# A change to a kernel

A Trainium2 kernel in Tile. Each change is traced through the code before it is run; then its result is given, and at the end why.

## The inputs

From the reference program:

~~~python
kernel_name = 'mk_adj_preln_d4_adj_256_d86bb6'
~~~

The reference program's inputs, by name, type and shape:

~~~text
x: float32 [128, 64, 256]
adj: float32 [64, 64]
L0_gnn_W1: float32 [512, 256]
L0_gnn_b1: float32 [512]
L0_gnn_g1: float32 [512]
L0_gnn_be1: float32 [512]
L0_gnn_W2: float32 [256, 512]
L0_gnn_b2: float32 [256]
L0_gnn_g2: float32 [256]
L0_gnn_be2: float32 [256]
L1_gnn_Wg0: float32 [256, 256]
L1_gnn_bg0: float32 [256]
L1_gnn_Wg1: float32 [256, 256]
L1_gnn_bg1: float32 [256]
L1_gnn_Wih: float32 [4, 1024, 256]
L1_gnn_Whh: float32 [4, 1024, 256]
L1_gnn_bih: float32 [4, 1024]
L1_gnn_bhh: float32 [4, 1024]
L2_gnn_Wqkv: float32 [256, 768]
L2_gnn_Wo: float32 [256, 256]
L3_gnn_W: float32 [256, 768]
~~~

## The kernel

This version passes the check below. Parts that the changes do not touch are left out, as marked.

~~~python
from contextlib import ExitStack
import concourse.bass as bass
import concourse.tile as tile
from concourse import mybir
from concourse.masks import make_identity
from concourse._compat import with_exitstack
F32 = mybir.dt.float32
AF = mybir.ActivationFunctionType
OP = mybir.AluOpType
AX = mybir.AxisListType
P = 128
EPS = 1e-5
# ... lines 13 to 36 left out
):
    nc = tc.nc
    B, T, D = x.shape
    H0 = w1t.shape[1]
    KD = D // P
    KH = H0 // P
    G = 4 * D
    KG = G // P
    SKIP = wih_t.shape[0]
    HEADS = 4
    HD = D // HEADS
    CH = 512
    NJ = CH // P
    NB = CH // T
    NCH = B * T // CH
    SUP = 2
    Q = P // 32
    assert 2 * T == P and D == 2 * P and HD * 2 == P and NCH % SUP == 0
    xr = x.rearrange("b t d -> (b t) d").rearrange("(c j p) d -> c p j d", j=NJ, p=P)
    outr = out.rearrange("b t d -> (b t) d").rearrange("(c j p) d -> c p j d", j=NJ, p=P)
    const = ctx.enter_context(tc.tile_pool(name="const", bufs=1))
    res = ctx.enter_context(tc.tile_pool(name="res", bufs=1))
    small = ctx.enter_context(tc.tile_pool(name="small", bufs=4))
    def pool(name, bufs, side="left"):
        stack = ExitStack()
        return stack.enter_context(tc.tile_pool(name=name, bufs=bufs, side=side,
                                                reuse_waits="tile")), stack.close
    psum = []
    def banks_of(stage, **tags):
        if psum:
            psum.pop()[2]()
        stack = ExitStack()
        psum.append((stack.enter_context(tc.tile_pool(name=stage, bufs=1, space=bass.MemoryType.PSUM,
                                                      reuse_waits="tile")), tags, stack.close))
    def bank(name, tag="ps"):
        return psum[0][0].tile([P, CH], F32, tag=tag, name=name, bufs=psum[0][1][tag])
# ... lines 73 to 77 left out
    def rsqrt(dst, src, eps):
        nc.gpsimd.tensor_scalar(dst, src, eps, None, op0=OP.add)
        nc.gpsimd.tensor_tensor(dst, dst, mhalf[:, : dst.shape[1]], OP.pow)
# ... lines 81 to 85 left out
    mask2 = const.tile([P, T], F32, name="mask2")
    mask3 = const.tile([P, 2 * T], F32, name="mask3")
    bn1_sb = const.tile([P, 3, KH], F32, name="bn1_sb")
    bn2_sb = const.tile([P, 3, KD], F32, name="bn2_sb")
    def degrees(setup, others):
# ... lines 91 to 94 left out
        nc.vector.tensor_reduce(deg, once, AX.X, OP.add)
# ... lines 96 to 98 left out
    def normalized(setup, an, dinv):
        rows = setup.tile([P, P], F32, name="rows")
        nc.vector.tensor_scalar(rows, an, dinv, None, op0=OP.mult)
        pt = bank("pt_ahat")
        nc.tensor.transpose(pt[:, :P], rows, ident)
        return pt
    def masks(setup):
# ... lines 106 to 110 left out
        for e in range(2):
            r = slice(e * T, (e + 1) * T)
            nc.vector.tensor_copy(mask2[r, :], causal[r, r])
            for i in range(2):
                nc.vector.tensor_scalar(mask3[r, i * T : (i + 1) * T], adj_bd[r, r], 0.0, NEG,
                                        op0=OP.is_equal, op1=OP.mult)
    def keep_busy(n, name):
        ps = bank(f"idle_{name}")
        for i in range(n):
            nc.tensor.transpose(ps[:, :P], ident, ident)
    def ln_stats(src, name, tiles=range(NJ)):
# ... lines 122 to 124 left out
        for i, j in enumerate(tiles):
            nc.vector.bn_stats(st[:, i, :], src[:, j, :])
# ... lines 127 to 130 left out
    def ln_moments(src, name, tiles):
# ... lines 132 to 134 left out
        for i, j in enumerate(tiles):
            nc.vector.bn_stats(st[:, i, :], src[:, j, :])
# ... lines 137 to 141 left out
    def ln_apply(dst, src, mv, rstd, name, tiles=range(NJ), by_pool=False):
# ... lines 143 to 149 left out
        for i, j in enumerate(tiles):
            nc.scalar.activation(dst[:, j, :], src[:, j, :], AF.Relu, bias=nmr[:, i : i + 1],
                                 scale=rstd[:, i : i + 1])
    def apply_halves(dst, src, stats, name):
# ... lines 154 to 156 left out
        for j in range(NJ):
            nc.scalar.activation(dst[:, j, :], src[:, j, :], AF.Relu, bias=nmr[:, j : j + 1],
# ... lines 159 to 161 left out
    def half(r):
        return slice(r * T, (r + 1) * T)
    def aggregate(src, mat, name):
        banks = [bank(f"agg{e}_{name}").rearrange("p (k j t) -> p k j t", j=NJ, t=T) for e in range(2)]
        for j in range(NJ):
            for k in range(KD):
                for i in range(2):
                    for e in range(2):
                        f = slice(k * P + i * T, k * P + (i + 1) * T)
                        nc.tensor.matmul(banks[e][half(i), k, j, :], src[half(e), j, f],
                                         mat[half(e), half(e)], start=True, stop=True)
        return [ps.rearrange("p k j t -> p (k j) t") for ps in banks]
    def to_channels(dst, src, name):
        for k in range(KD):
            ps = bank(f"tc{k}_{name}")
            pv = ps.rearrange("p (a r h n) -> p h r a n", a=Q, r=2, h=2)
            for j in range(NJ):
                nc.tensor.transpose(pv[:, j // 2, j % 2], src[:, j, k * P : (k + 1) * P], ident)
# ... lines 180 to 183 left out
    def to_tokens(src, name):
        banks = [bank(f"at{h}_{name}") for h in range(NJ // 2)]
        for j in range(NJ):
            for k in range(KD):
                f = j % 2 * D + k * P
                nc.tensor.transpose(banks[j // 2][:, f : f + P], src(k, j), ident)
        return banks
    dram = ctx.enter_context(tc.tile_pool(name="dram", bufs=4, space=bass.MemoryType.DRAM))
    def put(mid, name, tag="far", bufs=12):
        far = dram.tile([P, Q, CH * KD // Q], F32, tag=tag, name=f"far_{name}", bufs=bufs)
        nc.sync.dma_start(far, mid)
        return far
    def get(dst, far):
        src = far.rearrange("(a t) b n -> b t a n", a=Q)
        for b in range(Q):
            nc.sync.dma_start(dst[b * 32 : (b + 1) * 32], src[b])
    def reorder(dst, far, pairs):
        for i in range(2):
            for e in range(2):
                q = 2 * i + e if pairs else 2 * e + i
                v = far.rearrange("(x y n) (z r) d -> x y n z (r d)", x=2, y=2, r=2)
# ... lines 205 to 214 left out
    def add_squares(dst, base, src):
        for h in range(2):
            q = slice(h * Q // 2, (h + 1) * Q // 2)
            def part(a):
                return a.rearrange("p j (k q c) -> p q (j k) c", k=KD, q=Q)[:, q]
            nc.vector.tensor_add(part(dst), part(base), src[:, q].rearrange("p q (n c) -> p q n c", c=32))
    def bn_steps(stats, bn, pool, name, biased):
        n = stats.shape[1]
# ... lines 223 to 225 left out
        for m in range(n):
# ... lines 227 to 235 left out
            if not biased:
                nc.vector.scalar_tensor_tensor(sh[:, one], bn[:, 0, one], sc[:, one], sh[:, one],
                                               op0=OP.mult, op1=OP.add)
            yield sc, sh
    def differences(engine, dst, b11, b12, b21, b22, third=None):
# ... lines 241 to 245 left out
    GATES = (0, 2, 3, 1)
# ... lines 247 to 272 left out
    def apply0(c, *tiles):
# ... lines 274 to 278 left out
        for j in tiles:
            nc.scalar.activation(hs[c][:, j, :], xts[c][:, j, :], AF.Relu, bias=nmr[:, j : j + 1],
                                 scale=rstd[:, j : j + 1])
    def aggregate0(c, by_both=True):
        aggs[c] = l0.tile([P, KD, CH], F32, tag="agg", name=f"agg_{c}")
        dst = aggs[c].rearrange("p k (j e t) -> p e (k j) t", e=2, t=T)
        for e, ps in enumerate(aggregate(hs.pop(c), ahat_t, f"a{c}")):
# ... lines 286 to 297 left out
    def block1(c, m, agg):
        ps = bank(f"z1_{c}_{m}")
# ... lines 300 to 303 left out
    class Seven1:
        def __init__(self, c):
            self.c, self.banks = c, {}
            agg = aggs.pop(c)
            b = {(k, j): agg[:, k, halves2[j]] for k in range(KD) for j in range(2)}
            t = l0b.tile([P, KH, CH], F32, tag="h1", name=f"t1_{c}").rearrange("p k n -> p (k n)")
            n = CH // 2
            self.z = t[:, 4 * n : 6 * n]
            t = [t[:, i * n : (i + 1) * n] for i in range(4)]
            self.sums = differences(nc.gpsimd, t, b[0, 0], b[0, 1], b[1, 0], b[1, 1])
            self.at = {1: b[0, 0], 2: b[1, 0], 3: b[1, 1], 4: t[3], 5: t[0], 6: t[1], 7: t[2]}
        def product(self, kind, tag):
            first = tag not in self.banks
            if first:
                self.banks[tag] = bank(f"{tag}1_{self.c}")
            for i in range(2):
                if kind in (1, 2, 4):
                    m, k = {1: (0, 0), 2: (0, 1), 4: (1, 1)}[kind]
                    w = w1_sb[:, k, (2 * m + i) * P : (2 * m + i + 1) * P]
                else:
                    w = w1_sums[:, {5: 0, 6: 1, 7: 2, 3: 3}[kind], i * P : (i + 1) * P]
                nc.tensor.matmul(self.banks[tag][:, i * CH // 2 : (i + 1) * CH // 2], w, self.at[kind],
                                 start=first and not i, stop=True, skip_group_check=True)
        def part(self, m, j):
# ... lines 328 to 330 left out
        def copy(self, m, j, tag):
            nc.scalar.copy(self.part(m, j), self.ps(tag))
        def add(self, m, j, tag):
            nc.vector.tensor_add(self.part(m, j), self.part(m, j), self.ps(tag))
        def c11(self):
            nc.gpsimd.tensor_tensor(self.part(0, 0), self.part(0, 0),
                                    self.z.rearrange("p (i n) -> p i n", i=2), OP.add)
    def relu2(c, k):
        nc.scalar.activation(h1[c][:, k, :], z1[c][k], AF.Relu, bias=sh1[:, k : k + 1],
                             scale=sc1[:, k : k + 1])
    def product2(chunks, by_block):
        banks = {(c, m): bank(f"z2_{c}_{m}") for c in chunks for m in range(KD)}
# ... lines 343 to 353 left out
    class Seven2:
        def __init__(self, c):
            self.c, self.banks = c, {}
            self.b = {(k, j): a[:, :, halves2[j]] for k, a in enumerate(z1whole[c]) for j in range(2)}
        def relu(self, *ks):
            for k in ks:
                one = slice(k, k + 1)
                nc.scalar.activation(z1[self.c][k], z1[self.c][k], AF.Relu, bias=sh1[:, one],
                                     scale=sc1[:, one])
        def begin(self):
# ... lines 364 to 367 left out
            self.at = {1: b[0, 0], 2: b[1, 0], 3: b[1, 1], 4: t[3], 5: t[0], 6: t[1], 7: t[2]}
        def product(self, kind, tag):
            first = tag not in self.banks
            if first:
                self.banks[tag] = bank(f"{tag}2_{self.c}")[:, : CH // 2]
            for k in range(KH // 2):
                if kind in (1, 2, 4):
                    m, i = {1: (0, 0), 2: (0, 1), 4: (1, 1)}[kind]
                    w = w2_sb[:, i * KH // 2 + k, m * P : (m + 1) * P]
                else:
                    w = w2_sums[:, {5: 0, 6: 1, 7: 2, 3: 3}[kind], k, :]
                right = self.at[kind] if hasattr(self, "at") else self.b[{1: (0, 0), 2: (1, 0)}[kind]]
                nc.tensor.matmul(self.banks[tag], w, right[:, k, :], start=first and not k, stop=True,
                                 skip_group_check=True)
        def part(self, m, j):
            return z2[self.c][:, m, halves2[j]]
        def copy(self, m, j, tag):
            nc.scalar.copy(self.part(m, j), self.banks[tag])
        def add(self, m, j, tag):
            nc.vector.tensor_add(self.part(m, j), self.part(m, j), self.banks[tag])
        def stats(self, m):
            nc.vector.bn_stats(st2[:, m, self.c, :], z2[self.c][:, m, :])
    with tc.manual_schedule(engines={mybir.EngineType.PE, mybir.EngineType.DVE,
                                     mybir.EngineType.Activation, mybir.EngineType.Pool,
                                     mybir.EngineType.SP}):
        for e in range(2):
            r = slice(e * T, (e + 1) * T)
# ... lines 395 to 406 left out
        nc.vector.tensor_scalar(others, ident, -1.0, 1.0, op0=OP.mult, op1=OP.add)
# ... lines 408 to 450 left out
    def sums_of(dst, a):
        return [lambda d=d, u=u, v=v, op=op: nc.gpsimd.tensor_tensor(dst[:, d], u, v, op)
                for d, u, v, op in ((0, a[:, 0, 1], a[:, 1, 1], OP.add),
# ... lines 454 to 456 left out
    with tc.manual_schedule(engines={mybir.EngineType.PE, mybir.EngineType.DVE,
# ... lines 458 to 462 left out
        for _ in range(NJ):
# ... lines 464 to 484 left out
        for c in range(2, NCH - 1):
# ... lines 486 to 491 left out
            a.product(2, "Z")
# ... lines 493 to 495 left out
            if z:
                z.product(7, "X")
                z.add(1, 1, "X")
# ... lines 499 to 501 left out
            a.product(1, "X")
# ... lines 503 to 507 left out
            a.product(5, "Y")
# ... lines 509 to 512 left out
            if z:
                z.product(4, "X")
# ... lines 515 to 521 left out
            a.product(6, "X")
            a.copy(0, 1, "X")
            apply0(c + 2, 3)
            a.product(3, "Y")
            a.add(0, 1, "Y")
# ... lines 527 to 529 left out
        for m in range(KH):
            if not m:
                a.product(7, "X")
                a.add(1, 1, "X")
                stats1(c - 1, 0, 1)
            if m == 1:
                a.product(4, "X")
# ... lines 537 to 554 left out
    with tc.manual_schedule(engines={mybir.EngineType.PE}):
        banks = product2([0, 1], True)
# ... lines 557 to 570 left out
        def weight_transposes(blocks):
            for f in blocks:
                ps = bank(f"wt_{f}")
# ... lines 574 to 577 left out
        products_far = dram.tile([P, KD, 2 * D], F32, tag="wqv", name="wqv_far", bufs=1)
        def weight_products():
            products_sb = stage.tile([P, 16, P], F32, tag="ws", name="ws_p", bufs=2)[:, : 4 * KD]
            products_sb = products_sb.rearrange("p (k c) f -> p k (c f)", k=KD)
            products = [products_sb[:, :, i * D : (i + 1) * D] for i in range(2)]
            for m in range(KD):
                ps = bank(f"c1_{m}")
# ... lines 585 to 588 left out
            for a in range(KD):
                for dst, lhs, rhs in ((products[0], 0, wt[:, KD : 2 * KD, :]),
                                      (products[1], 2 * KD, wo_sb)):
                    ps = bank(f"wp_{a}_{lhs}")
# ... lines 593 to 596 left out
            nc.scalar.dma_start(products_far, products_sb)
            ps = bank("c2")
            for k in range(KD):
                nc.tensor.matmul(ps[:, :D], c1[:, k, :], wg1_st[:, k, :], start=(k == 0),
                                 stop=(k == KD - 1))
            return ps
        def weight_sums(p, q):
            w = stage.tile([P, 16, P], F32, tag="ws", name=f"ws_{p}_{q}", bufs=2)
            for i, src in enumerate((wih_t, whh_t)):
                nc.sync.dma_start(
                    w[:, 8 * i : 8 * i + 4, :].rearrange("p (k c) f -> p k (c f)", k=KD),
                    src[p - 1].rearrange("(k p) f -> p k f", p=P)[:, :, q * D : (q + 1) * D])
            yield
            v = w.rearrange("p (i b) f -> p i b f", i=2)
# ... lines 611 to 619 stand in the diff
    tc.no_sync_barrier()
    with tc.manual_schedule(engines={mybir.EngineType.PE, mybir.EngineType.DVE,
                                     mybir.EngineType.Activation, mybir.EngineType.Pool}):
        sevens = {c: Seven2(c) for c in range(2, NCH - 1)}
        sevens[2].relu(2, 3, 0, 1)
        for c in range(2, NCH - 1):
            a, b, z = sevens[c], sevens.get(c + 1), sevens.get(c - 1)
            weights = weight_sums(*wanted.pop(0)) if wanted else None
            if weights:
                next(weights)
            a.product(2, "Z")
            if c == 2:
                a.begin()
                for f in a.sums:
# ... lines 634 to 638 left out
            if z:
                z.product(7, "X")
                z.add(1, 1, "X")
            if b:
                b.relu(1)
            a.product(1, "X")
# ... lines 645 to 647 left out
            a.product(5, "Y")
# ... lines 649 to 651 left out
            a.add(0, 0, "Z")
# ... lines 653 to 655 left out
            if z:
                z.product(4, "X")
# ... lines 658 to 664 left out
            a.product(6, "X")
# ... lines 666 to 674 left out
            a.product(3, "Y")
            a.add(0, 1, "Y")
# ... lines 677 to 682 left out
        a.product(7, "X")
        a.add(1, 1, "X")
        a.stats(0)
        weight_transposes(range(2, 3 * KD))
        a.product(4, "X")
# ... lines 688 to 692 left out
        banks = product2([c], False)
# ... lines 694 to 703 left out
    w1, close_w1 = pool("w1", 1)
    l1, close_l1 = pool("l1", 2)
    l1r, close_l1r = pool("l1r", 2, "right")
    wg0_sb = w1.tile([P, KD, D], F32, name="wg0_sb")
    wg1_sb = w1.tile([P, KD, D], F32, name="wg1_sb")
    nc.sync.dma_start(wg0_sb, wg0.rearrange("(k p) f -> p k f", p=P))
    nc.sync.dma_start(wg1_sb, wg1.rearrange("(k p) f -> p k f", p=P))
    bias = const.tile([P, SKIP, KG], F32, name="bias")
    bias2 = const.tile([P, SKIP, KG], F32, name="bias2")
    nc.sync.dma_start(bias, bih)
    nc.sync.dma_start(bias2, bhh)
    wih1 = w1.tile([P, 3, 7, P], F32, name="wih1")
    def load_single():
        rest = l1.tile([P, KD, CH], F32, tag="cell", name="wih1_rest", bufs=1)[:, 0, : 3 * P]
        rest = rest.rearrange("p (g f) -> p g f", g=3)
        for g, q in enumerate(GATES[:3]):
            raw = wih_t[0].rearrange("(k p) (q f) -> p k q f", p=P, f=D)[:, :, q]
            nc.sync.dma_start(wih1[:, g, 0], raw[:, 0, :P])
            nc.sync.dma_start(rest[:, g], raw[:, 0, P:])
            nc.sync.dma_start(wih1[:, g, 1:3], raw[:, 1].rearrange("p (c f) -> p c f", c=KD))
        yield
        w = wih1.rearrange("p g s f -> p s g f")
        for dst, a, b, op in ((3, rest, w[:, 2], OP.add), (4, w[:, 3], w[:, 0], OP.subtract),
                              (5, w[:, 0], rest, OP.subtract), (6, w[:, 1], w[:, 4], OP.subtract)):
            nc.gpsimd.tensor_tensor(w[:, dst], a, b, op)
        yield
    coming = [(p, q) for _ in range(NCH // SUP) for p in range(2, SKIP + 1) for q in GATES]
    wsets = {}
# ... lines 732 to 738 stand in the diff
        one = slice(m, m + 1)
        if c == 0 and not m or c == 1:
            nc.scalar.activation(y[:, m, :], z2[c][:, m, :], AF.Identity, bias=sh2[:, one],
                                 scale=sc2[:, one])
        else:
            nc.vector.tensor_scalar(y[:, m, :], z2[c][:, m, :], sc2[:, one], sh2[:, one],
                                    op0=OP.mult, op1=OP.add)
    def conv_tile(c):
        t = l1.tile([P, KD * CH], F32, tag="cv", name=f"cv_{c}", bufs=2)
        return t.rearrange("p (k n) -> p k n", k=KD), t.rearrange("p (j d) -> p j d", d=D)
    def by_batch(agg):
        return agg.rearrange("p k (j e t) -> p e (k j) t", e=2, t=T)
    def product_v(c, agg):
        banks = [bank(f"v1_{c}_{m}") for m in range(KD)]
# ... lines 753 to 762 left out
    def product_u(c, v):
        banks = [bank(f"u1_{c}_{t}").rearrange("p (j d) -> p j d", d=D) for t in range(NJ // 2)]
# ... lines 765 to 769 left out
    def biased(u, banks):
        for t, ps in enumerate(banks):
# ... lines 772 to 776 left out
    def first_convolutions(c):
# ... lines 778 to 782 left out
        banks = to_tokens(lambda k, j: y[:, k, j * P : (j + 1) * P], f"b{c}")
# ... lines 784 to 786 left out
        for i, ps in enumerate(banks):
# ... lines 788 to 792 left out
        for i, part in enumerate(parts):
            ln_apply(h, xs[c], *stats[i], f"b{c}{i}", part)
            yield
        for e, ps in enumerate(aggregate(h, adjt_bd, f"b{c}")):
# ... lines 797 to 806 left out
        for e, ps in enumerate(aggregate(h, adjt_bd, f"c{c}")):
            to_hT(c, e, ps)
        yield
    def convolutions(c):
# ... lines 811 to 818 left out
        far = put(mid, f"y{c}")
        dst = y.rearrange("p k (q n) -> p (k q) n", q=2)
        get(dst, far)
# ... lines 822 to 829 left out
        banks = aggregate(h, adjt_bd, f"b{c}")
        yield
        for e, ps in enumerate(banks):
            nc.vector.tensor_copy(by_batch(y)[:, e], ps)
        yield
        banks = product_v(c, y)
        yield
        bounded(y, banks)
        yield
        banks = product_u(c, y)
        yield
        biased(h, banks)
        yield
        banks = aggregate(h, adjt_bd, f"c{c}")
        yield
# ... lines 845 to 851 stand in the diff
        inner = nb // 2 if odd else nb
        def tokens(k, s, j):
            v = hv[:, k, s : s + (nw - 1) * p + 1 : p, :]
            if odd:
                return v[:, :, j * inner : (j + 1) * inner]
            return v[:, j * nw // 2 : (j + 1) * nw // 2, :]
        return nw, nb, inner, tokens
# ... lines 859 to 871 stand in the diff
        bs = bias[:, p - 1, :]
        odd = nw % 2
        def cols(s):
            return slice(s, s + (nw - 1) * p + 1, p)
        def folded(t):
            return t.rearrange("p (a b) -> p a b", b=inner)
        def columns_of(t):
            return t.rearrange("p (j a b) -> p j a b", j=2, b=inner)
        def natural(t):
            if odd:
                return t.rearrange("p a (j b) -> p j a b", j=2)
            return t.rearrange("p (j a) b -> p j a b", j=2)
        gates = l1.tile([P, 4, KD, CH], F32, tag="gates", name=f"gates_{name}", bufs=1)
        cells = l1.tile([P, KD, CH], F32, tag="cell", name=f"cell_{name}", bufs=1)
        hn = l1.tile([P, KD, CH], F32, tag="hs", name=f"hs_{name}", bufs=1)
        hd = l1.tile([P, 4, CH // 2], F32, tag="hd", name=f"hd_{name}", bufs=1)
        def gate(q, c, part=slice(0, n)):
            return gates[:, q, c, part]
        def act(q, c, part, src):
            nc.scalar.activation(gate(q, c, part), src, AF.Tanh if q == 2 else AF.Sigmoid,
                                 bias=bs[:, q * KD + c : q * KD + c + 1])
        halves = [slice(0, m), slice(m, n)]
        every = slice(0, n)
        def new_state(s, c, part, engine=nc.vector):
            if s < p - 1:
                nc.vector.tensor_mul(hn[:, c, part], gate(3, c, part), gate(2, c, part))
            elif part == every:
                nc.vector.tensor_mul(natural(hv[:, c, cols(s), :]), columns_of(gate(3, c)),
                                     columns_of(gate(2, c)))
            else:
                j = halves.index(part)
                engine.tensor_tensor(tokens(c, s, j), folded(gate(3, c, part)),
                                     folded(gate(2, c, part)), OP.mult)
        b = {(k, j): hn[:, k, halves[j]] for k in range(KD) for j in range(2)}
# ... lines 906 to 939 stand in the diff
            def __init__(self, q, s):
                self.q, self.s = q, s
                self.banks, self.of = {}, {1: "x", 6: "x", 7: "x", 4: "x", 5: "y", 2: "z", 3: "z"}
            def psum(self, kind):
                return self.banks[self.of[kind]][:, m:n] if kind == 3 else self.banks[self.of[kind]][:, :m]
            def product(self, kind, parts="xh"):
                tag = self.of[kind]
                for part in parts:
                    first = tag not in self.banks
                    if first:
                        self.banks[tag] = bank(f"{tag}{self.q}_{name}_{self.s}", tag)
                    i = "xh".index(part)
                    nc.tensor.matmul(folded(self.psum(kind)), wsets[p, self.q][:, BLOCKS[kind][i], :],
                                     (ox[self.s] if part == "x" else oh)[kind], start=first,
                                     stop=(part == "h"), skip_group_check=True)
            def copy(self, kind):
                nc.scalar.copy(gate(self.q, kind // 5, halves[kind // 5]), self.psum(kind))
            def add(self, dst, a, kind):
                nc.vector.tensor_add(gate(self.q, *dst), gate(self.q, *a), self.psum(kind))
            def c11(self):
                self.add((0, halves[0]), (0, halves[0]), 2)
            def u4(self):
                self.add((0, halves[1]), (1, halves[1]), 6)
            def c12(self):
                self.add((0, halves[1]), (0, halves[1]), 3)
            def c22(self):
                self.add((1, halves[1]), (1, halves[1]), 7)
            def act(self, part):
                if part == 0:
                    act(self.q, 0, every, gate(self.q, 0))
                elif part == 1:
                    act(self.q, 1, halves[1], gate(self.q, 1, halves[1]))
                else:
                    act(self.q, 1, halves[0], self.psum(4))
        def each(us, *fs):
            for f in fs:
                for u in us:
                    f(u)
        def pe(kind, parts="xh"):
            return lambda u: u.product(kind, parts)
# ... lines 980 to 986 stand in the diff
            B = [Unit(q, s) for q in (1, 3)]
            if not last:
                ox[s + 1] = operands_x(p, hv, name, s + 1)
            each(A, pe(5, "h"), do("copy", 5), pe(1), do("copy", 1), pe(3, "h"), pe(6, "x"), pe(6, "h"),
                 pe(2, "h"), do("u4"), do("c11"), do("c12"))
            each(B, pe(5), do("copy", 5))
            each(A, do("act", 0), pe(7), do("c22"), do("act", 1))
            each(B[:1], pe(3), pe(2))
            each(A, pe(4), do("act", 2))
            if last:
                load_sets(2)
            nc.gpsimd.tensor_mul(gates[:, 0, :, :n], gates[:, 0, :, :n], gates[:, 2, :, :n])
            each(B[1:], pe(3), pe(2))
            each(B, pe(1), do("copy", 1))
            yield
            each(B, pe(6))
            A = [] if last else [Unit(q, s + 1) for q in (0, 2)]
            each(A, pe(5, "x"))
            def cell(c, part):
                nc.vector.tensor_mul(cells[:, c, part], cells[:, c, part], gate(1, c, part))
                nc.vector.tensor_add(cells[:, c, part], cells[:, c, part], gate(0, c, part))
                nc.scalar.activation(gate(2, c, part), cells[:, c, part], AF.Tanh)
            if last:
                each(B[:1], do("u4"), do("c11"), pe(7))
                each(B[1:], do("u4"), pe(7))
                each(B[:1], do("c22"), do("c12"), do("act", 0))
                each(B[1:], do("c22"), do("c11"), do("c12"), do("act", 0))
                cell(0, every)
            else:
                for u in B:
                    each([u], do("u4"), do("c11"), do("c12"), do("act", 0))
                cell(0, every)
                each(B, pe(7), do("c22"))
            each(B, do("act", 1))
            each(A[:1], pe(3, "x"), pe(2, "x"))
            new_state(s, 0, every)
            if not last:
                dh[0]()
            each(A[1:], pe(3, "x"), pe(2, "x"))
            each(B, pe(4))
            B[0].act(2)
            cell(1, halves[1])
            B[1].act(2)
            cell(1, halves[0])
            new_state(s, 1, halves[1])
            if not last:
                dh[1]()
            new_state(s, 1, halves[0], nc.gpsimd if follows and last else nc.vector)
            if last:
                load_sets(2)
                ending()
            else:
                dh[2]()
            yield
    def residual(c, hT):
# ... lines 1042 to 1047 left out
                    hT[:, k, :].rearrange("p (h t i j e) -> p i e j h t", h=Q // 2, i=SUP, j=NJ,
                                          e=2)[:, i, e])
        far = put(mid, f"h{c}")
        yield
        dst = hT[:, i, :].rearrange("p (q n) -> p q n", q=Q)
        get(dst, far)
        yield
        add_squares(xs[c], xs[c], dst)
        yield
    KINDS1 = {1: 0, 2: 1, 4: 2, 5: 3, 6: 4, 7: 5, 3: 6}
    def blocks(sc, hv):
        def tokens(k, j):
            if sc:
                return hv[:, k, j * T // 2 : (j + 1) * T // 2, :].rearrange("p t b -> p (t b)")
# ... lines 1062 to 1073 stand in the diff
            f()
        return t
    def single(b, name, t, ending):
        m = CH
        wide = b[0, 0].shape[1:]
        gates = l1.tile([P, 4, KD, CH], F32, tag="gates", name=f"gates_{name}", bufs=1)
        cells = l1.tile([P, KD, CH], F32, tag="cell", name=f"cell_{name}", bufs=1)
        more = l1.tile([P, KD, CH], F32, tag="hs", name=f"hs_{name}", bufs=1)
        bs = bias[:, 0, :]
        def folded(a):
            return a.rearrange("p (a b) -> p a b", b=wide[1]) if len(wide) > 1 else a
        def at(g, c, j):
            return (more if j else cells)[:, c, :m] if g == 2 else gates[:, 2 * g + j, c, :m]
        right = {1: b[0, 0], 2: b[1, 0], 3: b[1, 1]}
        ys, xs_ = [[bank(f"{n}_{name}_{g}", tag) for g, tag in enumerate(tags)]
                   for n, tags in (("y1", "yyz"), ("x1", "zxx"))]
        def ps(g, kind):
            return (ys if kind in (2, 5, 3) else xs_)[g][:, :m]
        def product(kind):
            for g in range(3):
                nc.tensor.matmul(folded(ps(g, kind)), wih1[:, g, KINDS1[kind], :], right[kind],
                                 start=kind in (2, 5, 1), stop=True, skip_group_check=True)
        def act(g, c, j, src=None):
            q = GATES[g]
            nc.scalar.activation(at(g, c, j), at(g, c, j) if src is None else src,
                                 AF.Tanh if q == 2 else AF.Sigmoid,
                                 bias=bs[:, q * KD + c : q * KD + c + 1])
        def cell(engine, c, j):
            engine.tensor_tensor(at(0, c, j), at(0, c, j), at(1, c, j), OP.mult)
        def tanh(c, j):
            nc.scalar.activation(at(0, c, j), at(0, c, j), AF.Tanh)
        def state(c, j):
            nc.vector.tensor_mul(b[c, j], folded(at(2, c, j)), folded(at(0, c, j)))
        def copy(dst, kind):
            for g in range(3):
                nc.scalar.copy(at(g, *dst), ps(g, kind))
        def add(dst, kind):
            for g in range(3):
                nc.vector.tensor_add(at(g, *dst), at(g, *dst), ps(g, kind))
        product(2)
# ... lines 1114 to 1119 left out
        product(1)
        add((0, 0), 1)
# ... lines 1122 to 1126 left out
        product(5)
        copy((1, 1), 5)
        tanh(0, 0)
        product(6)
# ... lines 1131 to 1133 left out
        product(3)
        add((0, 1), 3)
# ... lines 1136 to 1138 left out
        product(7)
        add((1, 1), 7)
# ... lines 1141 to 1147 left out
        product(4)
        act(0, 1, 0, ps(0, 4))
        tanh(1, 1)
        act(1, 1, 0, ps(1, 4))
        act(2, 1, 0, ps(2, 4))
        cell(nc.vector, 1, 0)
        tanh(1, 0)
        state(1, 1)
        state(1, 0)
        ending()
        yield
    operands = {}
    def lstms(sc, hT):
        hv = hT.rearrange("p k (t b) -> p k t b", t=T)
# ... lines 1162 to 1168 stand in the diff
        yield from single(blocks(sc, hv), names[1], operands.pop(1, None), lambda: ending(1))
        for p in range(2, SKIP + 1):
            yield from lstm(p, hv, names[p], p == SKIP and sc < NCH // SUP - 1, operands.pop(p),
                            lambda: ending(p))
    def new_hT(sc):
        hTs[sc] = l1r.tile([P, KD, SUP * CH], F32, tag="hT", name=f"hT_{sc}")
    st, steps = {}, {}
    def step(f):
        steps[f.__name__] = f
    def norm(c, l):
        st[c, "n" + l] = ln_stats(xs[c], f"n{l}_{c}")
    def apply(c, l, h):
        st[c, "h" + l] = h
# ... lines 1182 to 1186 left out
    def to_pairs(c):
        far = put(xs[c], f"n{c}")
        yield
        reorder(xs[c], far, True)
# ... lines 1191 to 1215 left out
    with tc.manual_schedule(engines={mybir.EngineType.PE, mybir.EngineType.DVE, mybir.EngineType.Pool,
                                     mybir.EngineType.SP}):
        new_hT(0)
        early = l1.tile([P, 4, KD, CH], F32, tag="gates", name="early", bufs=1)
        convs = {c: (convolutions if c >= SUP else first_convolutions)(c) for c in range(NCH)}
        aheads = {c: ahead(c) for c in range(NCH - SUP)}
        for n, i in enumerate(START):
            if n == 5:
                nc.vector.tensor_add(c2, c2_ps[:, :D], bg1_sb)
                nc.vector.tensor_add(bias, bias, bias2)
            for at, fill, name in ((6, 16, "d"), (9, 6, "e"), (10, 6, "f")):
                if n == at:
# ... lines 1228 to 1237 left out
    with tc.manual_schedule(engines={mybir.EngineType.PE, mybir.EngineType.DVE, mybir.EngineType.Pool,
                                     mybir.EngineType.Activation, mybir.EngineType.SP}):
        last = NCH // SUP - 1
        for sc in range(last + 1):
# ... lines 1242 to 1264 left out
            for n, _ in enumerate(lstms(sc, hTs[sc])):
# ... lines 1266 to 1284 left out
    def project_v(dst, hT, w, first, name, pairs=range(NJ // 2)):
        for t in pairs:
            ps = bank(f"v_{name}_{t}").rearrange("p (j d) -> p j d", d=D)
# ... lines 1288 to 1293 left out
    def project_t(m, hT, w, name):
        ps = bank(f"p{m}_{name}")
# ... lines 1296 to 1299 left out
    def shifted(s, n, name):
        mx = small.tile([P, n], F32, tag=f"mx{n}", name=f"mx_{name}")
        nc.vector.tensor_reduce(mx, s, AX.X, OP.max)
        nc.gpsimd.tensor_tensor(s, s, mx[:, :, None].to_broadcast([P, n, T]), OP.subtract)
    def sums(s, n, name):
        sm = small.tile([P, n], F32, tag=f"sm{n}", name=f"sm_{name}")
        nc.vector.tensor_reduce(sm, s, AX.X, OP.add)
        return sm
    def divided(s, sm, n, name):
        rs = small.tile([P, n], F32, tag=f"rs{n}", name=f"rs_{name}")
        nc.vector.reciprocal(rs, sm)
        nc.vector.tensor_mul(s, s, rs[:, :, None].to_broadcast([P, n, T]))
    def transposed(dst, src, n, name):
        for b in range(0, n, NJ):
            w = min(n - b, NJ)
            ps = bank(f"tr_{name}_{b}")
            for i in range(w):
                nc.tensor.transpose(
                    ps[:, i * P : (i + 1) * P],
                    src[:, 2 * (b + i) : 2 * (b + i) + 2, :].rearrange("p r t -> p (r t)"), ident)
            d = dst[:, b : b + w, :].rearrange("p j n -> p (j n)")
            nc.scalar.copy(d, ps[:, : w * P])
    def columns(j, e):
        b = (j // 2 * 2 + e) * 2 + j % 2
        return slice(b * T, (b + 1) * T)
# ... lines 1325 to 1352 left out
    def score2(c):
        q, hT = st.pop((c, "q2")), st[c, "hT2"]
        ps = bank(f"s2_{c}")[:, : NJ * T].rearrange("p (j t) -> p j t", t=T)
# ... lines 1356 to 1360 left out
        st[c, "s2"] = s = l2.tile([P, NJ, T], F32, tag="s2", name=f"s2_{c}")
        nc.vector.scalar_tensor_tensor(s, ps, float(D) ** -0.5,
                                       mask2[:, None, :].to_broadcast([P, NJ, T]),
                                       op0=OP.mult, op1=OP.add)
# ... lines 1365 to 1377 left out
    def out2(c):
        att, v = st.pop((c, "att2")), st.pop((c, "v2"))
        ps = [bank(f"o2_{c}_{r}").rearrange("p (h d) -> p h d", d=D) for r in range(2)]
        for h in range(2):
            for a in range(Q):
                for r in range(2):
                    q = slice(a % 2 * T + h * 32, a % 2 * T + (h + 1) * 32)
# ... lines 1385 to 1389 left out
    def keep(c):
        st[c, "far"] = put(xs[c], f"x{c}")
    @step
    def back(c):
        st[c, "x"] = x = l2.tile([P, NJ, D], F32, tag="x", name=f"x_{c}")
        reorder(x, st.pop((c, "far")), False)
# ... lines 1396 to 1409 left out
        ps = project_t(KD * k + m, st[c, "hT3"], w3_sb, f"{'qk'[k]}3_{c}")
# ... lines 1411 to 1418 left out
    def ring_places():
        pool = l3[0]
        l3.append(pool.tile([P, 2, 4, P], F32, tag="ws", name="ws3", bufs=1))
        a = w3_sb[:, :, : 2 * D].rearrange("p k (i m f) -> p k m i f", i=2, m=KD)
        d = l3[1].rearrange("p i s f -> p s i f")
        for dst, x, y, op in ((0, a[:, 0, 1], a[:, 1, 1], OP.add), (1, d[:, 0], a[:, 0, 0], OP.subtract),
# ... lines 1425 to 1436 left out
    def seven(c, kind, tag):
        first = (c, tag) not in st
        if first:
            st[c, tag] = bank(f"{tag}7_{c}")
        for i in range(2):
            m, k = {1: (0, 0), 2: (0, 1), 4: (1, 1)}.get(kind, (0, 0))
            w = (w3_sb[:, k, i * D + m * P : i * D + (m + 1) * P] if kind in (1, 2, 4) else
                 l3[1][:, i, {5: 0, 6: 1, 7: 2, 3: 3}[kind], :])
            nc.tensor.matmul(
                st[c, tag][:, i * CH // 2 : (i + 1) * CH // 2].rearrange("p (a n) -> p a n", n=P), w,
                st[c, "o7"][kind], start=first and not i, stop=True, skip_group_check=True)
# ... lines 1448 to 1498 left out
    def scores(c):
        q, kk = st.pop((c, "q3")), st.pop((c, "k3"))
        st[c, "s3"] = s = l2.tile([P, NJ * HEADS, T], F32, tag="s3", name=f"s3_{c}")
        sv = s.rearrange("p (t m r j) k -> p r (t m) (j k)", m=KD, r=2, j=2)
        ps = [bank(f"s3_{c}_{r}").rearrange("p (t m j k) -> p t m j k", m=KD, j=2, k=T)
# ... lines 1504 to 1512 left out
    def masked(sv, ps):
        nc.vector.scalar_tensor_tensor(sv, ps, float(HD) ** -0.5,
                                       mask3[:, None, :].to_broadcast([P, ps.shape[1], 2 * T]),
                                       op0=OP.mult, op1=OP.add)
    @step
    def score3(c):
        s, sv, ps = scores(c)
# ... lines 1520 to 1550 left out
    def out3(c):
        att, v = st.pop((c, "att3")), st.pop((c, "v3"))
        ps = [bank(f"o3_{c}_{r}").rearrange("p (t d) -> p t d", d=D) for r in range(2)]
# ... lines 1554 to 1557 left out
    def store(c):
        o = l2.tile([P, NJ, D], F32, tag="o", name=f"o_{c}")
        for r, ps in enumerate(st.pop((c, "o3"))):
# ... lines 1561 to 1570 left out
    def halves(f):
# ... lines 1572 to 1581 left out
    @halves
# ... lines 1583 to 1585 left out
    @halves
    def sum3(c, t):
        st[c, "sm3", t] = sums(st[c, "s3", t], N3, f"3{t}_{c}")
    @halves
    def divide3(c, t):
        divided(st[c, "s3", t], st[c, "sm3", t], N3, f"3{t}_{c}")
    @halves
    def turn3(c, t):
        if not t:
            st[c, "att3"] = l2.tile([P, NJ // 2 * HEADS, P], F32, tag="att3", name=f"att3_{c}")
        ps = bank(f"tr_3{t}_{c}")
# ... lines 1597 to 1605 left out
    @halves
    def out3(c, t):
        att, v = st[c, "att3"], st[c, "v3"]
        st[c, "o3", t] = [bank(f"o3_{c}_{t}_{r}")[:, :D] for r in range(2)]
        products3(st[c, "o3", t], att, v, t)
    @halves
# ... lines 1612 to 1661 left out
    psum.pop()[2]()
def kernel(**inputs):
# ... lines 1664 to 1669 left out
    device = {
        "x": a["x"],
        "adj": a["adj"],
        "adj_t": a["adj"].T,
        "w1t": a["L0_gnn_W1"].T,
        "w2t": a["L0_gnn_W2"].T,
# ... lines 1676 to 1691 left out
    for name, v in device.items():
        v = np.ascontiguousarray(v)
        arrays[f"in_{name}_dram"] = v
        args.append(nc.dram_tensor(f"in_{name}_dram", v.shape, mybir.dt.from_np(v.dtype),
                                   kind="ExternalInput").ap())
    args.append(nc.dram_tensor("out_dram", a["x"].shape, F32, kind="ExternalOutput").ap())
# ... lines 1698 to 1701 left out
~~~

## The check

Each version is built for the chip and then run in the instruction-level simulator with its race detector on. The run must end, and the outputs must be finite and agree with the reference within bounds. A version can fail by a data race, a semaphore race, a deadlock, NaN or inf, wrong values, a read of memory that it has not written, or a refusal by the build. The simulator fills memory that was never written with NaN and refuses most reads of bytes that still belong to an earlier tile. Tile gives a tile its slot at its first write; tiles of one tag take their slots in the order in which the code first writes them, while other ready work may be reordered; a deadlock over slots is found when the kernel is built.

## Change 1, to the kernel above

~~~diff
--- before.py
+++ after.py
@@ -611,9 +611,9 @@
             for dst, a, b, op in ((4, 1, 3, OP.add), (5, 4, 0, OP.subtract), (6, 0, 1, OP.subtract),
                                   (7, 2, 5, OP.subtract)):
                 nc.gpsimd.tensor_tensor(v[:, :, dst], v[:, :, a], v[:, :, b], op)
-            far = dram.tile([P, 15, P], F32, tag=f"ws{p}{q}", name=f"wfar_{p}_{q}", bufs=1)
-            nc.sync.dma_start(far[:, :9], w[:, :9])
-            nc.sync.dma_start(far[:, 9:], w[:, 10:])
+            far = dram.tile([P, 14, P], F32, tag=f"ws{p}{q}", name=f"wfar_{p}_{q}", bufs=1)
+            for at, n, src in ((0, 1, 0), (1, 7, 2), (8, 6, 10)):
+                nc.sync.dma_start(far[:, at : at + n], w[:, src : src + n])
             wfar[p, q] = far
             yield
         wanted = [(p, q) for p in range(2, SKIP + 1) for q in GATES]
@@ -732,7 +732,7 @@
     def load_sets(n):
         for _ in range(min(n, len(coming))):
             p, q = coming.pop(0)
-            wsets[p, q] = w1.tile([P, 15, P], F32, tag="wset", name=f"wset_{p}_{q}", bufs=6)
+            wsets[p, q] = w1.tile([P, 14, P], F32, tag="wset", name=f"wset_{p}_{q}", bufs=6)
             nc.sync.dma_start(wsets[p, q], wfar[p, q])
     hTs = {}
     def scaled(y, c, m):
@@ -845,7 +845,7 @@
         for e, ps in enumerate(banks):
             to_hT(c, e, ps)
             yield
-    BLOCKS = {1: (0, 8), 2: (2, 9), 3: (7, 14), 4: (3, 10), 5: (4, 11), 6: (5, 12), 7: (6, 13)}
+    BLOCKS = {1: (0, 7), 2: (1, 8), 3: (6, 13), 4: (2, 9), 5: (3, 10), 6: (4, 11), 7: (5, 12)}
     def columns_x(p, hv):
         nw, nb = hv.shape[2] // p, hv.shape[3]
         odd = nw % 2
@@ -859,13 +859,13 @@
     def operands_x(p, hv, name, s):
         nw, nb, inner, tokens = columns_x(p, hv)
         m = nw * nb // 2
-        t = l1.tile([P, 7 * (T // 3) * NB], F32, tag="xd", name=f"xd_{name}_{s}", bufs=2)
+        t = l1.tile([P, 2 * CH], F32, tag="xd", name=f"xd_{name}_{s}", bufs=3)
         t = [t[:, i * m : (i + 1) * m].rearrange("p (a b) -> p a b", b=inner) for i in range(4)]
         b = {(k, j): tokens(k, s, j) for k in range(KD) for j in range(2)}
         for f in differences(nc.gpsimd, t, b[0, 0], b[0, 1], b[1, 0], b[1, 1]):
             f()
         return {5: t[0], 6: t[1], 7: t[2], 4: t[3], 1: b[0, 0], 2: b[1, 0], 3: b[1, 1]}
-    def lstm(p, hv, name, follows, x1, ending):
+    def lstm(p, hv, name, follows, ox, ending):
         nw, nb, inner, tokens = columns_x(p, hv)
         n = nb * nw
         m = n // 2
@@ -906,34 +906,42 @@
         dh = differences(nc.vector, [hd[:, i, :m] for i in range(4)], b[0, 0], b[0, 1], b[1, 0], b[1, 1])
         oh = {i: folded(a) for i, a in {1: b[0, 0], 2: b[1, 0], 3: b[1, 1], 4: hd[:, 3, :m],
                                         5: hd[:, 0, :m], 6: hd[:, 1, :m], 7: hd[:, 2, :m]}.items()}
-        ox = {1: x1}
-        banks = {(q, c): bank(f"g{q}_{name}_{c}", tag) for q, tag in ((0, "y"), (2, "z"), (3, "x"))
-                 for c in range(KD)}
-        def first_acts(*qs):
-            for q in qs:
-                for c in range(KD):
-                    nc.scalar.activation(
-                        columns_of(gate(q, c)),
-                        natural(banks[q, c][:, :n].rearrange("p (w b) -> p w b", b=nb)),
-                        AF.Tanh if q == 2 else AF.Sigmoid, bias=bs[:, q * KD + c : q * KD + c + 1])
         def first_cell(c):
             nc.vector.tensor_mul(cells[:, c, :n], gate(0, c), gate(2, c))
             nc.scalar.activation(gate(2, c), cells[:, c, :n], AF.Tanh)
-        products = [(q, c, k) for k in range(KD) for q in GATES[:3] for c in range(KD)]
-        for at, (q, c, k) in enumerate(products):
-            if at == 6:
-                yield
-            nc.tensor.matmul(
-                banks[q, c][:, :n].rearrange("p (w b) -> p w b", b=nb), wsets[p, q][:, 2 * k + c, :],
-                hv[:, k, : (nw - 1) * p + 1 : p, :], start=(k == 0), stop=(k == KD - 1))
-        first_acts(0, 2)
+        class First:
+            def __init__(self, q, tags):
+                self.q, self.ps = q, [bank(f"{t}{q}_{name}_{i}", t) for i, t in enumerate(tags)]
+            def psum(self, kind):
+                return self.ps[kind in (2, 3)][:, m:n] if kind in (5, 3) else self.ps[kind in (2, 3)][:, :m]
+            def product(self, kind):
+                nc.tensor.matmul(folded(self.psum(kind)), wsets[p, self.q][:, BLOCKS[kind][0], :], ox[0][kind],
+                                 start=kind in (1, 2), stop=True, skip_group_check=True)
+            def copy(self, c, j, kind):
+                nc.scalar.copy(gate(self.q, c, halves[j]), self.psum(kind))
+            def add(self, dst, a, kind):
+                nc.vector.tensor_add(gate(self.q, dst[0], halves[dst[1]]),
+                                     gate(self.q, a[0], halves[a[1]]), self.psum(kind))
+        firsts = [First(q, tags) for q, tags in ((0, "yz"), (2, "yz"), (3, "xx"))]
+        def all_first(kind, *fs):
+            for u in firsts:
+                u.product(kind)
+                for f in fs:
+                    f(u)
+        all_first(1, lambda u: u.copy(0, 0, 1))
+        all_first(5, lambda u: u.copy(1, 1, 5))
+        yield
+        all_first(3)
+        all_first(2, lambda u: u.add((0, 0), (0, 0), 2))
+        all_first(6, lambda u: u.add((0, 1), (1, 1), 6), lambda u: u.add((0, 1), (0, 1), 3),
+                  lambda u: act(u.q, 0, every, gate(u.q, 0)))
         first_cell(0)
-        first_acts(3)
+        all_first(7, lambda u: u.add((1, 1), (1, 1), 7), lambda u: act(u.q, 1, halves[1], gate(u.q, 1, halves[1])))
+        new_state(0, 0, every)
+        dh[0]()
+        all_first(4, lambda u: act(u.q, 1, halves[0], u.psum(4)))
         first_cell(1)
-        for c in range(KD):
-            new_state(0, c, every)
-            if not c:
-                dh[0]()
+        new_state(0, 1, every)
         dh[1]()
         dh[2]()
         class Unit:
@@ -980,7 +988,7 @@
         def do(f, *a):
             return lambda u: getattr(u, f)(*a)
         A = [Unit(q, 1) for q in (0, 2)]
-        each(A, pe(5, "x"), pe(3, "x"), pe(2, "x"))
+        each(A, pe(3, "x"), pe(2, "x"), pe(5, "x"))
         yield
         for s in range(1, p):
             last = s == p - 1
@@ -1062,12 +1070,10 @@
             return hv[:, k, :, j * NB : (j + 1) * NB]
         return {(k, j): tokens(k, j) for k in range(KD) for j in range(2)}
     def block_sums(b, name):
-        t = []
+        t, wide = [], b[0, 0].shape[1:]
         for i in range(2):
-            part = l1.tile([P, 7 * (T // 3) * NB], F32, tag="xd", name=f"xd_{name}_{i}", bufs=2)
-            for a in range(0, 2 * CH, CH):
-                v = part[:, a : a + CH]
-                wide = b[0, 0].shape[1:]
+            part = l1.tile([P, 2 * CH], F32, tag="xd", name=f"xd_{name}_{i}", bufs=3)
+            for v in (part[:, :CH], part[:, CH:]):
                 t.append(v.rearrange("p (a b) -> p a b", b=wide[1]) if len(wide) > 1 else v)
         a = b[0, 0], b[0, 1], b[1, 0], b[1, 1]
         for f in differences(nc.vector, t, *a)[:1] + differences(nc.gpsimd, t, *a)[1:]:
@@ -1162,7 +1168,7 @@
         names = [f"{sc}_{p}" for p in range(SKIP + 1)]
         def ending(p):
             if p < SKIP:
-                operands[p + 1] = operands_x(p + 1, hv, names[p + 1], 1)
+                operands[p + 1] = {s: operands_x(p + 1, hv, names[p + 1], s) for s in range(2)}
             elif sc < NCH // SUP - 1:
                 nxt = hTs[sc + 1].rearrange("p k (t b) -> p k t b", t=T)
                 operands[1] = block_sums(blocks(sc + 1, nxt), f"{sc + 1}_1")
~~~

### Trace

1. Hunks in order.
- weight_sums: the DRAM tile `far` goes from 15 to 14 blocks, filled by three DMAs instead of two.
- load_sets: `wset` tiles become [P, 14, P], bufs=6.
- BLOCKS: renumbered.
- operands_x: tag `xd` becomes [P, 1024] with bufs=3 (was 1176 and 2). `lstm` now takes a dict `ox`.
- lstm step 0: twelve plain matmuls into six banks become class `First`, seven products per gate into two banks each (tags y, z, x).
- First Unit products: order 5,3,2 becomes 3,2,5.
- block_sums: `xd` tile shape and bufs.
- ending: builds operands for s=0 and s=1.

2. Weight blocks. `w` has 16 blocks, 8 for x and 8 for h: raw 0..3, then sums 4..7. The tuples (0,1,0), (1,7,2), (8,6,10) give far[0]=w0, far[1..7]=w2..w8 and far[8..13]=w10..w15. That is 1+7+6=14, so every block is written. Index map for x: raw 0→0, 2→1, 3→2, 4→3, 5→4, 6→5, 7→6. For h: w8→7, w10→8, w11→9, w12→10, w13→11, w14→12, w15→13. The old pairs were 2:(2,9), 3:(7,14), 4:(3,10); the new ones are 2:(1,8), 3:(6,13), 4:(2,9), and 5, 6, 7 move likewise. All seven agree. The stored copy of dropped x block 1 was read only by the removed expression `2 * k + c` among the printed lines.

3. Space. `wset`: 6·15·512=46080 bytes becomes 6·14·512=43008, so −3072. `xd`: 2·4704=9408 becomes 3·4096=12288, so +2880. The net is −192 bytes per partition.

4. Does an operand set fit in `xd`? T=64 and hv has 16 batches (SUP·NB). For p=2: nw=32, m=256, 4m=1024, which exactly fills 2·CH. For p=3: nw=21, m=168, 672. For p=4: m=128, 512. block_sums takes two halves of 512 in each of two tiles. All fit.

5. Can three `xd` slots deadlock? At the end of `single`, `ending()` follows `product(4)`, so both block_sums tiles have had their last read, and two tiles are asked for. In lstm, `ox[0]` is last read by `all_first(4, ...)`. At s=1 with p=3, `ox[s + 1] = operands_x(...)` asks for one while only `ox[1]` still has later reads. At the last step no further x product remains when `ending()` asks for two. At most two tiles are live ahead of any request.

6. Are the s=0 operands built from final hv? `ending()` stands after the last `new_state(s, 1, halves[0], ...)`, and in `single` after `state(1, 0)`. Both writes precede the reads in code order, so Tile orders them. At step 0 `new_state` writes `hn` and not `hv`, since `if s < p - 1` holds for p≥2.

7. Gate layout at step 0. Old acts scattered through `columns_of(gate(q, c))` from `natural(...)`, giving [half 0][half 1]. New products use `folded(...)` with operands shaped by `tokens`, which leaves the same halves at [:m] and [m:n]. The layouts agree.

8. Seven-product algebra. Unit gives c11=P1+P2, c12=P5+P1+P6+P3, c22=P5+P1+P6+P7 and act part 2=P1+P6+P7+P4, with 1, 6, 7, 4 accumulating in one region. First: `self.ps[kind in (2, 3)]` puts 1, 6, 7, 4 in ps[0][:m], 5 in ps[0][m:n], 2 in ps[1][:m], 3 in ps[1][m:n]. Copies and adds: (0,0)=P1, (1,1)=P5, (0,0)+=2, (0,1)=(1,1)+6, +=3, (1,1)+=7, and 4 straight into act. The sums agree, provided each region starts clean.

9. Does ps[0] start clean? The line is `start=kind in (1, 2)`. `all_first(1, ...)` comes first: start=True clears the bits of the whole bank and overwrites [:m]. Kind 5 follows with start=False into [m:n], where bits are clear, so it overwrites. Then 6, 7, 4 add to [:m]. This bank is right.

10. Does ps[1] start clean? The code order after the yield is
`all_first(3)`
`all_first(2, lambda u: u.add((0, 0), (0, 0), 2))`.
Kind 3 is therefore the first matmul into ps[1], and `3 in (1, 2)` is False, so it has start=False. The clearing matmul, kind 2, comes afterwards. The Trainium skill's page on PSUM says a matmul without the first flag adds where the written bit is set and overwrites where it is clear, and that the bits belong to the physical bank. A new tile does not clear them.

11. What are the bits when the first lstm (p=2) runs? Before it, `single` has m=CH=512 and writes `(ys if kind in (2, 5, 3) else xs_)[g][:, :m]`. Its z-tag tiles are y1 of g=2 and x1 of g=0, both over all 512 columns, which sets every bit in those banks. ScalarE and VectorE reads change no bits. `First` for q=0 and q=2 takes one z bank each. Pool bufs are in omitted lines, but any z slot reused from `single` has set bits in [256:512]. If there are more slots, rotation reaches used ones anyway: Unit writes z[m:n] with kind 3 and z[:m] with kind 2, again setting [:n]. For p=3 the region [168:336] lies inside the [:512] set at p=2.

12. Could kind 2's later start=True repair it? It clears bits across the bank but leaves data. ps[1][m:n] keeps P3 plus the former tile's values, and kind 3 is not issued again. `u.add((0, 1), (0, 1), 3)` then adds P3+old to c12, and `act(u.q, 0, every, ...)` passes it through sigmoid or tanh. The old contents are gate pre-activations, finite and not small, so half the tokens of channel block 0 are off in the gates and hence in the cell, hidden state and output.

13. Does another check catch it earlier? `skip_group_check=True` switches off the group check. The ps[1] region is written by its own tile before the VectorE read. Only the accumulate inside the matmul takes old bytes. Whether the simulator treats that as a refused read of an earlier tile is not shown; as the bits are followed, the add most plainly yields finite wrong sums.

14. Remaining places. The Unit order 3,2,5 keeps `start=first` per tag, so z opens on kind 3 with start=True and y on kind 5: legal. GpSimd touches only SBUF in the differences. `copy` and `act` on ScalarE and the adds on VectorE each take at most one PSUM input. No added access lacks an order that Tile provides.

15. Weighing. Indices, space, slots and operand life hold. One fault stands: kind 3 accumulates onto a bank whose bits a former tile left set, since the flag sits on kind 2. It is met on every schedule, at the first lstm. The forecast is wrong values, with a refused stale read as the second possibility.

Verdict before the run: it gives wrong values (chance of passing: 5 in 100).

### Result

The version read memory that it had not written, or went out of bounds.

~~~text
RuntimeError: Attempt to read data for psum tensor z0_0_2_1_3011 (id: 176) accessed memory that's potentially conflicting with
  - y1_0_1_2_2842 (line 72, id: 169)
~~~

## Trying a fix

Step 10 found this. By `First`'s naming, the message's `z0_0_2_1` is q=0's `ps[1]`, and `y1_0_1_2` is the `single` bank of step 11. The refused read is kind 3's accumulate onto it. The clearing flag must move from kind 2 to kind 3.

~~~diff
--- before.py
+++ after.py
@@ -917,5 +917,5 @@
             def product(self, kind):
                 nc.tensor.matmul(folded(self.psum(kind)), wsets[p, self.q][:, BLOCKS[kind][0], :], ox[0][kind],
-                                 start=kind in (1, 2), stop=True, skip_group_check=True)
+                                 start=kind in (1, 3), stop=True, skip_group_check=True)
             def copy(self, c, j, kind):
                 nc.scalar.copy(gate(self.q, c, halves[j]), self.psum(kind))
~~~

Kind 3 now clears the bank's bits and overwrites `[m:n]`. Kind 2 follows without the flag into `[:m]`, where the bits are clear, so it overwrites and leaves P3 alone. The other bank still opens on kind 1, and the `Unit` banks open by `first`. No tile, count or byte is added. The remaining risk is a second fault in `xd` slots, weight indices or left-out lines; the recount of the printed ones found none. Chance of passing: 87 in 100.

The patched version passed the check.

The run confirms that moving the flag removes the refused read; the patched version was not run on a chip. The patch cures the fault and gives up no part of the change. It adds no wait of its own. The printed `Unit` and `single` banks already open with a start, so no other printed place needs mending. `Unit` at s=1 also forms the name `z0_0_2_1`, but the patch leaves `Unit` untouched and the error goes.

## Why change 1 failed

The deciding rule is the Trainium skill's PSUM page: without `first_mm`, a matmul adds where the bit is set, and the bits belong to the physical bank. Before the change, `start=(k == 0)` put the flag on the first product of each bank. By the rule a chip would add the old values and give wrong sums without an error (not run).

The trace in hindsight. Steps 10 to 12 reached the cause, and step 11 even singles out the z-tag y1 tile of g=2 that the message prints.

Step 13 went wrong. It left open whether the simulator "treats that as a refused read of an earlier tile" and then settled for "finite wrong sums". The check as stated "refuses most reads of bytes that still belong to an earlier tile". A matmul with start False on set bits must read its destination, and those bytes still belonged to the earlier tile. Step 11's facts with the stated rule give a refused read before any comparison of values is reached. Step 15 repeated the error by ranking the refused read second. Step 12 is also loose where it calls the old contents "gate pre-activations": in the y1 bank that the message names, `single` starts afresh at kind 5 and adds kind 3, so it holds the partial sum P5+P3.

The other counts hold: 14 blocks, 46080 to 43008 bytes, 9408 to 12288 bytes, m of 256 and 168. The `Unit` order in step 14 is sound, and the patched version, which leaves all of these as the change made them, passes.

To carry over. When products sharing a PSUM bank are reordered, check that the start flag sits on the first matmul issued into that bank on the quadrants it writes, and that no later start comes while a partial sum there has still to be added to. On trn2 the other sound form is to zero the region from VectorE first and set no start flag on any of the matmuls. If an earlier tile left the written bits set there, expect this simulator to refuse the accumulate as a stale read before any values are compared.
